# Deeper software pipeline for the two-layer graph kernel: row-form scores on 32-column matmul tiles, block order fetch, reloaded inputs, and new pool sizes and step times

A Trainium2 kernel in Tile, reviewed for correctness before it was run.

## The reference

~~~python
import numpy as np
import jax
import jax.numpy as jnp
def _softmax(x, axis=-1):
    return jax.nn.softmax(x, axis=axis)
def _gelu(x):
    return jax.nn.gelu(x, approximate=True)
def _silu(x):
    return jax.nn.silu(x)
def _sigmoid(x):
    return jax.nn.sigmoid(x)
def _layernorm(x, axis=-1, eps=1e-5):
    m = jnp.mean(x, axis=axis, keepdims=True)
    v = jnp.var(x, axis=axis, keepdims=True)
    return (x - m) / jnp.sqrt(v + eps)
def _scatter_add(tgt, idx, src, axis=0):
    return tgt.at[idx].add(src)
def _segment_sum(src, seg, n):
    return jax.ops.segment_sum(src, seg, n)
kernel_name = 'mk_adj_preln_d2_adj_1024_4aee23'
def setup_inputs(seed: int = 0):
    np.random.seed(seed)
    _w = jnp.asarray
    def _rec_inputs():
        import jax
        import jax.numpy as jnp
        _gk = jax.random.key(seed)
        x = -0.0003929 + 0.9999 * jax.random.normal(jax.random.fold_in(_gk, 1), (32, 512, 1024), jnp.float32)
        _a = jax.random.bernoulli(jax.random.fold_in(_gk, 2), 0.015625, (512, 512))
        _a = jnp.logical_or(_a, jnp.swapaxes(_a, -1, -2))
        _a = jnp.logical_or(_a, jnp.eye(512, dtype=bool))
        _af = _a.astype(jnp.float32)
        _af = _af * jax.random.uniform(jax.random.fold_in(_gk, 3), (512, 512), jnp.float32, 0.05, 0.198159)
        adj = _af
        return x, adj
    x, adj = _rec_inputs()
    def _L0_gnn_setup():
        import jax, jax.numpy as jnp
        import numpy as np
        NEG_SLOPE = 0.01
        key = jax.random.key(seed)
        k1, k2, k3, k4, k5 = jax.random.split(key, 5)
        B, C, N, O = (32, 512, 1024, 512)
        x = jax.random.normal(k1, (B, C, N), dtype=jnp.float32)
        wq = jax.random.normal(k2, (C,), dtype=jnp.float32) * (1.0 / np.sqrt(C))
        wk = jax.random.normal(k3, (C,), dtype=jnp.float32) * (1.0 / np.sqrt(C))
        wm = jax.random.normal(k4, (O, C), dtype=jnp.float32) * (1.0 / np.sqrt(C))
        bm = jax.random.normal(k5, (O,), dtype=jnp.float32) * 0.01
        return {'x': x, 'wq': wq, 'wk': wk, 'wm': wm, 'bm': bm}
    _L0_gnn_all = _L0_gnn_setup()
    _L0_gnn_in = {k: v for k, v in _L0_gnn_all.items() if k in ('wq', 'wk', 'bm', )}
    del _L0_gnn_all
    def _L1_gnn_setup():
        import jax, jax.numpy as jnp
        import numpy as np
        DIM = 199
        K_HOP = 3
        def _khop_support(n, k):
            A = np.eye(n, dtype=np.float64)
            idx = np.arange(n)
            A[idx, (idx + 1) % n] = 1.0
            A[(idx + 1) % n, idx] = 1.0
            S = np.linalg.matrix_power(A, k)
            return (S > 0).astype(np.float32)
        key = jax.random.key(seed)
        kx, kk = jax.random.split(key)
        batch, n, f = (256, DIM, 1024)
        x = jax.random.normal(kx, (batch, n, f), dtype=jnp.float32)
        support = jnp.asarray(_khop_support(n, K_HOP))
        limit = float(np.sqrt(6.0 / (n + n)))
        kernel = jax.random.uniform(kk, (n, n), minval=-limit, maxval=limit, dtype=jnp.float32)
        bias = jnp.zeros((f,), dtype=jnp.float32)
        return {'x': x, 'support': support, 'kernel': kernel, 'bias': bias}
    _L1_gnn_all = _L1_gnn_setup()
    _L1_gnn_in = {k: v for k, v in _L1_gnn_all.items() if k in ('bias', )}
    del _L1_gnn_all
    return {
        "x": x,
        "adj": adj,
        "L0_gnn_wq": _L0_gnn_in["wq"],
        "L0_gnn_wk": _L0_gnn_in["wk"],
        "L0_gnn_bm": _L0_gnn_in["bm"],
        "L1_gnn_bias": _L1_gnn_in["bias"],
    }
def reference(x, adj, L0_gnn_wq, L0_gnn_wk, L0_gnn_bm, L1_gnn_bias):
    import jax
    import jax.numpy as jnp
    def _L0_gnn_ref(x, wq, wk, wm, bm):
        import jax, jax.numpy as jnp
        import numpy as np
        NEG_SLOPE = 0.01
        q = jnp.einsum('c,bcn->bn', wq, x)
        k = jnp.einsum('c,bcn->bn', wk, x)
        scores = q[:, None, :] + k[:, :, None]
        scores = jnp.where(scores > 0, scores, NEG_SLOPE * scores)
        att = jax.nn.softmax(scores, axis=-1)
        agg = jnp.einsum('bcn,bmn->bcm', x, att)
        out = jnp.einsum('oc,bcm->bom', wm, agg) + bm[None, :, None]
        return jax.nn.relu(out)
    def _L1_gnn_ref(x, support, kernel, bias):
        import jax, jax.numpy as jnp
        import numpy as np
        DIM = 199
        K_HOP = 3
        def _khop_support(n, k):
            A = np.eye(n, dtype=np.float64)
            idx = np.arange(n)
            A[idx, (idx + 1) % n] = 1.0
            A[(idx + 1) % n, idx] = 1.0
            S = np.linalg.matrix_power(A, k)
            return (S > 0).astype(np.float32)
        W = support * kernel
        out = jnp.einsum('bnf,nm->bmf', x, W)
        out = out + bias
        return out
    h = jnp.maximum(_layernorm(x, axis=-1), 0.0)
    x = x + _L0_gnn_ref(h, L0_gnn_wq, L0_gnn_wk, adj, L0_gnn_bm)
    h = jnp.maximum(_layernorm(x, axis=-1), 0.0)
    x = x + _L1_gnn_ref(h, adj, adj, L1_gnn_bias)
    return x
~~~

## The kernel before

This version passed the check below.

~~~python
from contextlib import ExitStack
import concourse.bass as bass
import concourse.tile as tile
from concourse import mybir
from concourse.bass import ts
from concourse.masks import make_identity, make_lower_triangular, make_upper_triangular
from concourse._compat import with_exitstack
F32 = mybir.dt.float32
BF16 = mybir.dt.bfloat16
U32 = mybir.dt.uint32
AF = mybir.ActivationFunctionType
ALU = mybir.AluOpType
AX = mybir.AxisListType
P = 128
HALF = 512
SLOPE = 0.01
EPS = 1e-5
DATA = 126
SPLIT = 31
ROUND = 12582912.0
FAR = -1.0e30
@with_exitstack
def kernel_body(
    ctx: ExitStack,
    tc: tile.TileContext,
    x: bass.AP,
    adj: bass.AP,
    wq: bass.AP,
    wk: bass.AP,
    bm: bass.AP,
    bias: bass.AP,
    out: bass.AP,
):
    nc = tc.nc
    B, C, N = x.shape
    NC = C // P
    NN = N // P
    NH = N // HALF
    NB = N // DATA + 1
    W = C + 1
    const = ctx.enter_context(tc.tile_pool(name="const", bufs=1))
    xp = ctx.enter_context(tc.tile_pool(name="xp", bufs=4 * NC))
    hp = ctx.enter_context(tc.tile_pool(name="hp", bufs=NC))
    vp = ctx.enter_context(tc.tile_pool(name="vp", bufs=5))
    vsp = ctx.enter_context(tc.tile_pool(name="vsp", bufs=1))
    tp = ctx.enter_context(tc.tile_pool(name="tp", bufs=3))
    gp = ctx.enter_context(tc.tile_pool(name="gp", bufs=2))
    rp = ctx.enter_context(tc.tile_pool(name="rp", bufs=4))
    wp = ctx.enter_context(tc.tile_pool(name="wp", bufs=1))
    sp = ctx.enter_context(tc.tile_pool(name="sp", bufs=2))
    dr = ctx.enter_context(tc.tile_pool(name="dr", bufs=1, space=bass.MemoryType.DRAM))
    ps = ctx.enter_context(tc.tile_pool(name="ps", bufs=2, space=bass.MemoryType.PSUM))
    ps_s = ctx.enter_context(tc.tile_pool(name="ps_s", bufs=1, space=bass.MemoryType.PSUM))
    adjn = gp.tile([P, NC, C], F32, tag="G", name="adjn")
    nc.sync.dma_start(adjn, adj.rearrange("(r p) c -> p r c", p=P))
    wqk = const.tile([P, NC, 2], F32, name="wqk")
    nc.scalar.dma_start(wqk[:, :, 0], wq.rearrange("(c p) -> p c", p=P))
    nc.scalar.dma_start(wqk[:, :, 1], wk.rearrange("(c p) -> p c", p=P))
    bm_sb = const.tile([P, NC], F32, name="bm_sb")
    nc.scalar.dma_start(bm_sb, bm.rearrange("(c p) -> p c", p=P))
    bias_sb = const.tile([P, N], F32, name="bias_sb")
    nc.scalar.dma_start(bias_sb, bias.partition_broadcast(P))
    ident = const.tile([P, P], F32, name="ident")
    make_identity(nc, ident)
    before = const.tile([P, P], F32, name="before")
    make_lower_triangular(nc, before, diag=False)
    mask_b = const.tile([P, P], F32, name="mask_b")
    make_upper_triangular(nc, mask_b, diag=False)
    nc.vector.memset(mask_b[:, 0:1], 1.0)
    mask_a = const.tile([P, P], F32, name="mask_a")
    make_lower_triangular(nc, mask_a, diag=True)
    nc.vector.memset(mask_a[:, 32:33], 1.0)
    ones = const.tile([P, P], F32, name="ones")
    nc.vector.memset(ones, 1.0)
    eps_sb = const.tile([P, 1], F32, name="eps_sb")
    nc.vector.memset(eps_sb, EPS)
    nbm = const.tile([P, NC], F32, name="nbm")
    nc.vector.tensor_scalar(nbm, bm_sb, -1.0, None, ALU.mult)
    vds = [dr.tile([NB * P, W], F32, name=f"vd_{i}") for i in range(2)]
    tds = [dr.tile([NB * P, 2 * W], F32, name=f"td_{i}") for i in range(2)]
    qds = [dr.tile([NN, P], F32, name=f"qd_{i}") for i in range(2)]
    pad = vp.tile([P, W], F32, tag="v", name="pad")
    nc.vector.memset(pad, 0.0)
    nc.vector.memset(pad[:, C : C + 1], FAR)
    for i in range(2):
        for h in range(NB):
            nc.sync.dma_start(vds[i][ts(h, P), :], pad)
    wmT = const.tile([P, NC, C], F32, name="wmT")
    for c in range(NC):
        pt = ps.tile([P, HALF], F32, tag="mm", name=f"pt_{c}")
        for o in range(NC):
            nc.tensor.transpose(pt[:, ts(o, P)], adjn[:, o, ts(c, P)], ident)
        nc.vector.tensor_copy(wmT[:, c, :], pt)
    wsq = const.tile([P, NC, C], F32, name="wsq")
    nc.gpsimd.tensor_tensor(wsq, adjn, adjn, ALU.mult)
    steps = []
    def at(t, f, *args):
        steps.append((t, len(steps), f, args))
    class Batch:
        pass
    def load(s):
        s.x = []
        for c in range(NC):
            t = xp.tile([P, N], F32, tag="x", name=f"x_{s.b}_{c}")
            nc.sync.dma_start(t, x[s.b, ts(c, P), :])
            s.x.append(t)
    def stats(s, layer, c):
        if c == 0:
            s.mv = sp.tile([P, NC, 2], F32, tag=f"mv{layer}", name=f"mv{layer}_{s.b}")
        st = sp.tile([P, NH, 6], F32, tag=f"st{layer}", name=f"st{layer}_{s.b}_{c}")
        for i in range(NH):
            nc.vector.bn_stats(st[:, i, :], s.x[c][:, ts(i, HALF)])
        nc.vector.bn_aggr(s.mv[:, c, :], st.rearrange("p i s -> p (i s)"))
    def norm(s, layer):
        std = sp.tile([P, NC], F32, tag=f"std{layer}", name=f"std{layer}_{s.b}")
        nc.scalar.activation(std, s.mv[:, :, 1], AF.Sqrt, bias=eps_sb)
        s.rstd = sp.tile([P, NC], F32, tag=f"rstd{layer}", name=f"rstd{layer}_{s.b}")
        nc.vector.reciprocal(s.rstd, std)
        s.nmr = sp.tile([P, NC], F32, tag=f"nmr{layer}", name=f"nmr{layer}_{s.b}")
        nc.vector.scalar_tensor_tensor(s.nmr, s.mv[:, :, 0], -1.0, s.rstd, ALU.mult, ALU.mult)
        s.h = []
    def relu(s, layer, c):
        h = hp.tile([P, N], F32, tag=f"h{layer}", name=f"h{layer}_{s.b}_{c}")
        nc.scalar.activation(
            h, s.x[c], AF.Relu, bias=s.nmr[:, c : c + 1], scale=s.rstd[:, c : c + 1]
        )
        s.h.append(h)
        if layer == 0:
            nc.gpsimd.tensor_scalar(
                s.x[c], s.x[c], bm_sb[:, c : c + 1], 1.0, ALU.add, ALU.mult
            )
        else:
            nc.gpsimd.tensor_tensor(s.x[c], s.x[c], bias_sb, ALU.add)
    def scores(s):
        pq = ps_s.tile([P, NN, 2], F32, tag="small", name=f"pq_{s.b}")
        for j in range(NN):
            for c in range(NC):
                nc.tensor.matmul(
                    pq[:, j, :], s.h[c][:, ts(j, P)], wqk[:, c, :],
                    start=(c == 0), stop=(c == NC - 1),
                )
        s.qk = sp.tile([P, 2, NN], F32, tag="qk", name=f"qk_{s.b}")
        nc.vector.tensor_copy(s.qk, pq.rearrange("p j t -> p t j"))
        pr = ps_s.tile([NN, P], F32, tag="small", name=f"pr_{s.b}")
        nc.tensor.transpose(pr, s.qk[:, 0, :], ident)
        qt = sp.tile([NN, P], F32, tag="qt", name=f"qt_{s.b}")
        nc.vector.tensor_copy(qt, pr)
        qd = qds[s.b % 2]
        nc.sync.dma_start(qd, qt)
        s.qrow = wp.tile([P, N], F32, tag="qrow", name=f"qrow_{s.b}")
        nc.sync.dma_start(s.qrow, qd.rearrange("j p -> (j p)").partition_broadcast(P))
    def factors(s):
        qmax = sp.tile([P, 1], F32, tag="qmax", name=f"qmax_{s.b}")
        nc.vector.tensor_reduce(qmax, s.qrow, AX.X, ALU.max)
        s.nq = sp.tile([P, 2], F32, tag="nq", name=f"nq_{s.b}")
        nc.vector.tensor_scalar(s.nq[:, 0:1], qmax, -1.0, None, ALU.mult)
        nc.vector.tensor_scalar(s.nq[:, 1:2], qmax, -SLOPE, None, ALU.mult)
        top = sp.tile([P, NN], F32, tag="top", name=f"top_{s.b}")
        nc.vector.tensor_scalar(top, s.qk[:, 1, :], qmax, 0.0, ALU.add, ALU.max)
        s.B = sp.tile([P, NN], F32, tag="B", name=f"B_{s.b}")
        nc.scalar.activation(s.B, top, AF.Exp, scale=SLOPE - 1.0)
        s.cnt = sp.tile([P, 3, NN], F32, tag="cnt", name=f"cnt_{s.b}")
        s.sgn = sp.tile([P, NN], F32, tag="sgn", name=f"sgn_{s.b}")
    def rank(s, j):
        qc = s.qk[:, 0, j : j + 1]
        junk = wp.tile([P, N], BF16, tag="junk", name=f"junk_{s.b}_{j}")
        first = 0.0
        if j:
            nc.vector.tensor_scalar(
                junk[:, 0 : j * P], s.qrow[:, 0 : j * P], qc, None, ALU.is_le, ALU.add,
                accum_out=s.cnt[:, 0, j : j + 1],
            )
            first = s.cnt[:, 0, j : j + 1]
        nc.vector.tensor_scalar(
            junk[:, j * P :], s.qrow[:, j * P :], qc, first, ALU.is_lt, ALU.add,
            accum_out=s.cnt[:, 1, j : j + 1],
        )
        nc.vector.scalar_tensor_tensor(
            junk[:, ts(j, P)], s.qrow[:, ts(j, P)], qc, before, ALU.is_equal, ALU.mult,
            accum_out=s.cnt[:, 2, j : j + 1],
        )
    def low(s, j):
        junk = wp.tile([P, N], BF16, tag="junk2", name=f"junk2_{s.b}_{j}")
        nc.scalar.activation(
            junk, s.qrow, AF.Sign, bias=s.qk[:, 1, j : j + 1], accum_out=s.sgn[:, j : j + 1]
        )
    def rows_of(rk, name, b):
        t = sp.tile([P, NN], F32, tag="it", name=f"it{name}_{b}")
        nc.vector.tensor_scalar(
            t, rk, 1.0 / DATA, 0.5 / DATA - 0.5, ALU.mult, ALU.add
        )
        nc.vector.tensor_scalar(t, t, ROUND, -ROUND, ALU.add, ALU.add)
        g = sp.tile([P, NN], F32, tag="ig", name=f"ig{name}_{b}")
        nc.vector.scalar_tensor_tensor(g, t, -float(DATA), rk, ALU.mult, ALU.add)
        nc.vector.tensor_scalar(g, g, SPLIT - 0.5, 1.0, ALU.is_gt, ALU.add)
        nc.vector.scalar_tensor_tensor(t, t, 2.0, rk, ALU.mult, ALU.add)
        idx = sp.tile([P, NN], U32, tag=f"idx{name}", name=f"idx{name}_{b}")
        nc.vector.tensor_tensor(idx, t, g, ALU.add)
        return idx
    def to_rows(s):
        rk = sp.tile([P, NN], F32, tag="rk", name=f"rk_{s.b}")
        nc.vector.tensor_tensor(rk, s.cnt[:, 1, :], s.cnt[:, 2, :], ALU.add)
        s.idx = rows_of(rk, "q", s.b)
    def from_rows(s):
        rk = sp.tile([P, NN], F32, tag="rk2", name=f"rk2_{s.b}")
        nc.vector.tensor_scalar(rk, s.sgn, -0.5, N / 2.0, ALU.mult, ALU.add)
        nc.vector.tensor_scalar(rk, rk, ROUND, -ROUND, ALU.add, ALU.add)
        s.idg = rows_of(rk, "r", s.b)
    def value(s, j):
        pv = ps.tile([P, HALF], F32, tag="mm", name=f"pv_{s.b}_{j}")
        for c in range(NC):
            nc.tensor.matmul(
                pv, s.h[c][:, ts(j, P)], wmT[:, c, :], start=(c == 0), stop=(c == NC - 1)
            )
        s.pv[j] = pv
    def spread(s, j):
        v = vp.tile([P, W], F32, tag="v", name=f"v_{s.b}_{j}")
        nc.gpsimd.tensor_copy(v[:, C:W], s.qk[:, 0, j : j + 1])
        nc.scalar.copy(v[:, 0:C], s.pv.pop(j))
        s.v[j] = v
    def scatter(s, j):
        nc.gpsimd.indirect_dma_start(
            vds[s.b % 2][:, :], bass.IndirectOffsetOnAxis(ap=s.idx[:, j : j + 1], axis=0),
            s.v.pop(j)[:, :], None,
        )
    def fetch(s):
        s.vs = vsp.tile([P, NB, W], F32, tag="vs", name=f"vs_{s.b}")
        for h in range(NB):
            g = h // 2 if h % 2 == 0 else NB - 1 - h // 2
            nc.sync.dma_start(s.vs[:, g, :], vds[s.b % 2][ts(g, P), :])
    def weights(s):
        s.w = sp.tile([P, 2, NB], F32, tag="w", name=f"w_{s.b}")
        nc.scalar.activation(s.w[:, 0, :], s.vs[:, :, C], AF.Exp, bias=s.nq[:, 0:1])
        nc.scalar.activation(
            s.w[:, 1, :], s.vs[:, :, C], AF.Exp, bias=s.nq[:, 1:2], scale=SLOPE
        )
        e = sp.tile([P, 2, NB], F32, tag="e", name=f"e_{s.b}")
        nc.vector.memset(e, 0.0)
        for h in range(NB - 2, -1, -1):
            nc.vector.tensor_tensor(
                e[:, 0, h : h + 1], e[:, 0, h + 1 : h + 2], s.w[:, 0, h + 1 : h + 2], ALU.add
            )
        for h in range(1, NB):
            nc.vector.tensor_tensor(
                e[:, 1, h : h + 1], e[:, 1, h - 1 : h], s.w[:, 1, h - 1 : h], ALU.add
            )
        pd = ps_s.tile([P, 2, NB], F32, tag="small", name=f"pd_{s.b}")
        for k, mask in enumerate((mask_a, mask_b)):
            nc.tensor.matmul(pd[:, k, :], mask, s.w[:, k, :], start=True, stop=False)
            nc.tensor.matmul(pd[:, k, :], ones, e[:, k, :], start=False, stop=True)
        s.den = sp.tile([P, 2, NB], F32, tag="den", name=f"den_{s.b}")
        nc.vector.tensor_copy(s.den, pd)
        nc.gpsimd.memset(s.vs[32:33, NB - 1, 0:C], 0.0)
        nc.gpsimd.memset(s.vs[0:1, 0, 0:C], 0.0)
    def stationary(s, i):
        s.sm[i] = []
        for k, (mask, h, row) in enumerate(((mask_a, NB - 1 - i, 32), (mask_b, i, 0))):
            m = sp.tile([P, P], F32, tag="sm", name=f"sm_{s.b}_{i}_{k}", bufs=6)
            nc.vector.tensor_scalar(
                m, mask, s.w[:, k, h : h + 1], ident[:, row : row + 1], ALU.mult, ALU.add
            )
            s.sm[i].append(m)
    def scan(s, i):
        s.pt[i] = []
        for k, h in enumerate((NB - 1 - i, i)):
            p = ps.tile([P, C], F32, tag="sc", name=f"sc_{s.b}_{i}_{k}", bufs=3)
            nc.tensor.matmul(p, s.sm[i][k], s.vs[:, h, 0:C], start=True, stop=True)
            s.pt[i].append(p)
        s.sm.pop(i)
    def sums(s, i):
        for k, h in enumerate((NB - 1 - i, i)):
            t = tp.tile([P, W], F32, tag="t", name=f"t_{s.b}_{i}_{k}")
            if k == 0:
                nc.vector.tensor_copy(t[:, 0:C], s.pt[i][k])
            else:
                nc.scalar.copy(t[:, 0:C], s.pt[i][k])
            if i < NB - 1:
                row, to = (32, h - 1) if k == 0 else (0, h + 1)
                nc.gpsimd.tensor_copy(s.vs[row : row + 1, to, 0:C], t[row : row + 1, 0:C])
            nc.gpsimd.tensor_copy(t[:, C:W], s.den[:, k, h : h + 1])
            nc.sync.dma_start(tds[s.b % 2][ts(h, P), k * W : (k + 1) * W], t)
        s.pt.pop(i)
    def gather(s, j):
        if j % 4 == 0:
            s.g[j // 4] = gp.tile([P, 4, 2 * W], F32, tag="G", name=f"g_{s.b}_{j // 4}")
        nc.gpsimd.indirect_dma_start(
            s.g[j // 4][:, j % 4, :], None,
            tds[s.b % 2][:, :], bass.IndirectOffsetOnAxis(ap=s.idg[:, j : j + 1], axis=0),
        )
    def share(s, i):
        g = s.g[i]
        bb = s.B[:, 4 * i : 4 * i + 4]
        den = sp.tile([P, 4], F32, tag="dn", name=f"dn_{s.b}_{i}")
        nc.vector.tensor_tensor(den, g[:, :, 2 * W - 1], bb, ALU.mult)
        nc.vector.tensor_tensor(den, den, g[:, :, W - 1], ALU.add)
        rd = sp.tile([P, 2, 4], F32, tag="rd", name=f"rd_{s.b}_{i}")
        nc.vector.reciprocal(rd[:, 0, :], den)
        nc.vector.tensor_tensor(rd[:, 1, :], rd[:, 0, :], bb, ALU.mult)
        s.r[i] = []
        for j in range(4):
            r = rp.tile([P, C], F32, tag="r", name=f"r_{s.b}_{i}_{j}")
            nc.scalar.mul(r, g[:, j, 0:C], rd[:, 0, j : j + 1])
            nc.vector.scalar_tensor_tensor(
                r, g[:, j, W : W + C], rd[:, 1, j : j + 1], r, ALU.mult, ALU.add
            )
            s.r[i].append(r)
    def turn(s, i, o):
        pt = ps.tile([P, HALF], F32, tag="tr", name=f"tr_{s.b}_{i}_{o}")
        for j in range(4):
            nc.tensor.transpose(pt[:, ts(j, P)], s.r[i][j][:, ts(o, P)], ident)
        xh = s.x[o][:, ts(i, HALF)]
        nc.vector.scalar_tensor_tensor(xh, pt, nbm[:, o : o + 1], xh, ALU.max, ALU.add)
    def propagate(s, c, i):
        pg = ps.tile([P, HALF], F32, tag="mm", name=f"pg_{s.b}_{c}_{i}")
        for r in range(NC):
            nc.tensor.matmul(
                pg, wsq[:, r, ts(c, P)], s.h[r][:, ts(i, HALF)],
                start=(r == 0), stop=(r == NC - 1),
            )
        s.pg[c, i] = pg
    def finish(s, c, i):
        xh = s.x[c][:, ts(i, HALF)]
        nc.vector.tensor_tensor(xh, xh, s.pg.pop((c, i)), ALU.add)
        if i == NH - 1:
            nc.sync.dma_start(out[s.b, ts(c, P), :], s.x[c])
    T = 76.0
    for b in range(B):
        s = Batch()
        s.b, s.pv, s.v, s.sm, s.pt, s.g, s.r, s.pg = b, {}, {}, {}, {}, {}, {}, {}
        t0 = b * T
        at(t0 - 65, load, s)
        for c in range(NC):
            at(t0 - 52 + 3 * c, stats, s, 0, c)
            at(t0 - 30 + 2 * c, relu, s, 0, c)
        at(t0 - 38, norm, s, 0)
        at(t0 - 17, scores, s)
        at(t0 - 8, factors, s)
        for j in range(NN):
            at(t0 - 7 + 2 * j, rank, s, j)
            at(t0 - 6 + 2 * j, low, s, j)
            at(t0 + 5 * j, value, s, j)
            at(t0 + 5 * j + 4.5, spread, s, j)
            at(t0 + max(5 * j + 5.5, 11 + j), scatter, s, j)
        at(t0 + 9, to_rows, s)
        at(t0 + 11, from_rows, s)
        at(t0 + 46, fetch, s)
        at(t0 + 66, weights, s)
        for i in range(NB):
            at(t0 + 70 + 4.5 * i, stationary, s, i)
            at(t0 + 76.1 + 4.5 * i, scan, s, i)
            at(t0 + 78.5 + 4.5 * i, sums, s, i)
        for j in range(NN):
            at(t0 + 118 + 1.5 * j, gather, s, j)
        for i in range(2):
            at(t0 + 126 + 7 * i, share, s, i)
            for o in range(NC):
                at(t0 + 132 + 7 * i + o, turn, s, i, o)
        for c in range(NC):
            at(t0 + 152 + 2 * c, stats, s, 1, c)
            at(t0 + 162 + 2 * c, relu, s, 1, c)
        at(t0 + 160, norm, s, 1)
        for c in range(NC):
            for i in range(NH):
                u = 2 * c + i
                at(t0 + 195 + 4.1 * u, propagate, s, c, i)
                at(t0 + 199 + 4.1 * u, finish, s, c, i)
    steps.sort(key=lambda e: e[:2])
    with tc.manual_schedule():
        for _, _, f, args in steps:
            f(*args)
_INS = ["x", "adj", "L0_gnn_wq", "L0_gnn_wk", "L0_gnn_bm", "L1_gnn_bias"]
def kernel(**inputs):
    import numpy as _np
    import concourse.bacc as _bacc
    import concourse.tile as _tile
    from concourse import mybir as _mybir
    from concourse.bass_utils import run_bass_kernel_spmd as _run
    nc = _bacc.Bacc("TRN2", target_bir_lowering=False, num_devices=1)
    arrays, args = {}, []
    for name in _INS:
        a = _np.ascontiguousarray(inputs[name])
        arrays[f"in_{name}_dram"] = a
        args.append(
            nc.dram_tensor(f"in_{name}_dram", a.shape, _mybir.dt.from_np(a.dtype), kind="ExternalInput").ap()
        )
    shape = inputs["x"].shape
    args.append(nc.dram_tensor("out_0_dram", shape, _mybir.dt.float32, kind="ExternalOutput").ap())
    with _tile.TileContext(nc) as tc:
        kernel_body(tc, *args)
    r = _run(nc, [arrays], core_ids=[0])
    return r.results[0]["out_0_dram"]
~~~

## The change

The version stretches each batch over more steps and sets a new start interval, so that ranking, scattering, scanning and propagating of several batches overlap. The input rows are loaded once for the first layer norm and again shortly before the residual add, which frees the long-lived x buffers. The q and k scores are made directly as rows by 32-column matmuls into four partition quadrants, and transposes then give the column form. The sorted value blocks are fetched in groups of three, ordered so that a group can be reused as soon as the scan has passed it, and the gathered rows are scaled in place.

~~~diff
--- before.py
+++ after.py
@@ -16,10 +16,12 @@
 SLOPE = 0.01
 EPS = 1e-5
 DATA = 126
 SPLIT = 31
+QUAD = 32
 ROUND = 12582912.0
 FAR = -1.0e30
+ORDER = (4, 3, 5, 2, 6, 1, 7, 0, 8)
 @with_exitstack
 def kernel_body(
     ctx: ExitStack,
     tc: tile.TileContext,
@@ -36,25 +38,27 @@
     NC = C // P
     NN = N // P
     NH = N // HALF
     NB = N // DATA + 1
+    NQ = N * QUAD // P
     W = C + 1
     const = ctx.enter_context(tc.tile_pool(name="const", bufs=1))
-    xp = ctx.enter_context(tc.tile_pool(name="xp", bufs=4 * NC))
+    xp = ctx.enter_context(tc.tile_pool(name="xp", bufs=5))
+    yp = ctx.enter_context(tc.tile_pool(name="yp", bufs=7))
     hp = ctx.enter_context(tc.tile_pool(name="hp", bufs=NC))
     vp = ctx.enter_context(tc.tile_pool(name="vp", bufs=5))
-    vsp = ctx.enter_context(tc.tile_pool(name="vsp", bufs=1))
-    tp = ctx.enter_context(tc.tile_pool(name="tp", bufs=3))
+    vsp = ctx.enter_context(tc.tile_pool(name="vsp", bufs=5))
+    tp = ctx.enter_context(tc.tile_pool(name="tp", bufs=4))
     gp = ctx.enter_context(tc.tile_pool(name="gp", bufs=2))
-    rp = ctx.enter_context(tc.tile_pool(name="rp", bufs=4))
     wp = ctx.enter_context(tc.tile_pool(name="wp", bufs=1))
     sp = ctx.enter_context(tc.tile_pool(name="sp", bufs=2))
     dr = ctx.enter_context(tc.tile_pool(name="dr", bufs=1, space=bass.MemoryType.DRAM))
     ps = ctx.enter_context(tc.tile_pool(name="ps", bufs=2, space=bass.MemoryType.PSUM))
     ps_s = ctx.enter_context(tc.tile_pool(name="ps_s", bufs=1, space=bass.MemoryType.PSUM))
     adjn = gp.tile([P, NC, C], F32, tag="G", name="adjn")
     nc.sync.dma_start(adjn, adj.rearrange("(r p) c -> p r c", p=P))
-    wqk = const.tile([P, NC, 2], F32, name="wqk")
+    wqk = const.tile([P, NC, QUAD], F32, name="wqk")
+    nc.vector.memset(wqk, 0.0)
     nc.scalar.dma_start(wqk[:, :, 0], wq.rearrange("(c p) -> p c", p=P))
     nc.scalar.dma_start(wqk[:, :, 1], wk.rearrange("(c p) -> p c", p=P))
     bm_sb = const.tile([P, NC], F32, name="bm_sb")
     nc.scalar.dma_start(bm_sb, bm.rearrange("(c p) -> p c", p=P))
@@ -77,9 +81,9 @@
     nbm = const.tile([P, NC], F32, name="nbm")
     nc.vector.tensor_scalar(nbm, bm_sb, -1.0, None, ALU.mult)
     vds = [dr.tile([NB * P, W], F32, name=f"vd_{i}") for i in range(2)]
     tds = [dr.tile([NB * P, 2 * W], F32, name=f"td_{i}") for i in range(2)]
-    qds = [dr.tile([NN, P], F32, name=f"qd_{i}") for i in range(2)]
+    qds = [dr.tile([P // QUAD, NQ], F32, name=f"qd_{i}") for i in range(2)]
     pad = vp.tile([P, W], F32, tag="v", name="pad")
     nc.vector.memset(pad, 0.0)
     nc.vector.memset(pad[:, C : C + 1], FAR)
     for i in range(2):
@@ -103,8 +107,14 @@
         for c in range(NC):
             t = xp.tile([P, N], F32, tag="x", name=f"x_{s.b}_{c}")
             nc.sync.dma_start(t, x[s.b, ts(c, P), :])
             s.x.append(t)
+    def reload(s, c):
+        t = yp.tile([P, N], F32, tag="y", name=f"y_{s.b}_{c}")
+        nc.sync.dma_start(t, x[s.b, ts(c, P), :])
+        s.x[c] = t
+    def shift(s, c):
+        nc.gpsimd.tensor_scalar(s.x[c], s.x[c], bm_sb[:, c : c + 1], 1.0, ALU.add, ALU.mult)
     def stats(s, layer, c):
         if c == 0:
             s.mv = sp.tile([P, NC, 2], F32, tag=f"mv{layer}", name=f"mv{layer}_{s.b}")
         st = sp.tile([P, NH, 6], F32, tag=f"st{layer}", name=f"st{layer}_{s.b}_{c}")
@@ -119,46 +129,50 @@
         s.nmr = sp.tile([P, NC], F32, tag=f"nmr{layer}", name=f"nmr{layer}_{s.b}")
         nc.vector.scalar_tensor_tensor(s.nmr, s.mv[:, :, 0], -1.0, s.rstd, ALU.mult, ALU.mult)
         s.h = []
     def relu(s, layer, c):
-        h = hp.tile([P, N], F32, tag=f"h{layer}", name=f"h{layer}_{s.b}_{c}")
+        h = hp.tile(
+            [P, N], F32, tag=f"h{layer}", name=f"h{layer}_{s.b}_{c}", bufs=NC + 1 - layer
+        )
         nc.scalar.activation(
             h, s.x[c], AF.Relu, bias=s.nmr[:, c : c + 1], scale=s.rstd[:, c : c + 1]
         )
         s.h.append(h)
-        if layer == 0:
-            nc.gpsimd.tensor_scalar(
-                s.x[c], s.x[c], bm_sb[:, c : c + 1], 1.0, ALU.add, ALU.mult
-            )
-        else:
+        if layer == 1:
             nc.gpsimd.tensor_tensor(s.x[c], s.x[c], bias_sb, ALU.add)
     def scores(s):
-        pq = ps_s.tile([P, NN, 2], F32, tag="small", name=f"pq_{s.b}")
-        for j in range(NN):
-            for c in range(NC):
+        pq = ps_s.tile([P, NQ], F32, tag="small", name=f"pq_{s.b}")
+        for c in range(NC):
+            for g in range(P // QUAD):
                 nc.tensor.matmul(
-                    pq[:, j, :], s.h[c][:, ts(j, P)], wqk[:, c, :],
+                    pq[ts(g, QUAD), :], wqk[:, c, :], s.h[c][:, ts(g, NQ)],
                     start=(c == 0), stop=(c == NC - 1),
                 )
+        s.qr = sp.tile([P, NQ], F32, tag="qr", name=f"qr_{s.b}", bufs=1)
+        nc.vector.tensor_copy(s.qr, pq)
+        qd = qds[s.b % 2]
+        nc.sync.dma_start(qd, s.qr[0:P:QUAD, :])
+        s.qrow = wp.tile([P, N], F32, tag="qrow", name=f"qrow_{s.b}")
+        nc.sync.dma_start(s.qrow, qd.rearrange("g n -> (g n)").partition_broadcast(P))
+    def columns(s):
+        pr = ps_s.tile([P, NQ // P, P], F32, tag="small", name=f"pr_{s.b}")
+        for i in range(NQ // P):
+            nc.tensor.transpose(pr[:, i, :], s.qr[:, ts(i, P)], ident)
         s.qk = sp.tile([P, 2, NN], F32, tag="qk", name=f"qk_{s.b}")
-        nc.vector.tensor_copy(s.qk, pq.rearrange("p j t -> p t j"))
-        pr = ps_s.tile([NN, P], F32, tag="small", name=f"pr_{s.b}")
-        nc.tensor.transpose(pr, s.qk[:, 0, :], ident)
-        qt = sp.tile([NN, P], F32, tag="qt", name=f"qt_{s.b}")
-        nc.vector.tensor_copy(qt, pr)
-        qd = qds[s.b % 2]
-        nc.sync.dma_start(qd, qt)
-        s.qrow = wp.tile([P, N], F32, tag="qrow", name=f"qrow_{s.b}")
-        nc.sync.dma_start(s.qrow, qd.rearrange("j p -> (j p)").partition_broadcast(P))
+        for t in range(2):
+            nc.vector.tensor_copy(
+                s.qk[:, t, :].rearrange("p (g i) -> p g i", i=NQ // P),
+                pr.rearrange("p i (g r) -> p g i r", r=QUAD)[:, :, :, t],
+            )
     def factors(s):
         qmax = sp.tile([P, 1], F32, tag="qmax", name=f"qmax_{s.b}")
         nc.vector.tensor_reduce(qmax, s.qrow, AX.X, ALU.max)
         s.nq = sp.tile([P, 2], F32, tag="nq", name=f"nq_{s.b}")
         nc.vector.tensor_scalar(s.nq[:, 0:1], qmax, -1.0, None, ALU.mult)
         nc.vector.tensor_scalar(s.nq[:, 1:2], qmax, -SLOPE, None, ALU.mult)
         top = sp.tile([P, NN], F32, tag="top", name=f"top_{s.b}")
         nc.vector.tensor_scalar(top, s.qk[:, 1, :], qmax, 0.0, ALU.add, ALU.max)
-        s.B = sp.tile([P, NN], F32, tag="B", name=f"B_{s.b}")
+        s.B = sp.tile([P, NN], F32, tag="B", name=f"B_{s.b}", bufs=4)
         nc.scalar.activation(s.B, top, AF.Exp, scale=SLOPE - 1.0)
         s.cnt = sp.tile([P, 3, NN], F32, tag="cnt", name=f"cnt_{s.b}")
         s.sgn = sp.tile([P, NN], F32, tag="sgn", name=f"sgn_{s.b}")
     def rank(s, j):
@@ -193,9 +207,9 @@
         g = sp.tile([P, NN], F32, tag="ig", name=f"ig{name}_{b}")
         nc.vector.scalar_tensor_tensor(g, t, -float(DATA), rk, ALU.mult, ALU.add)
         nc.vector.tensor_scalar(g, g, SPLIT - 0.5, 1.0, ALU.is_gt, ALU.add)
         nc.vector.scalar_tensor_tensor(t, t, 2.0, rk, ALU.mult, ALU.add)
-        idx = sp.tile([P, NN], U32, tag=f"idx{name}", name=f"idx{name}_{b}")
+        idx = sp.tile([P, NN], U32, tag=f"idx{name}", name=f"idx{name}_{b}", bufs=3)
         nc.vector.tensor_tensor(idx, t, g, ALU.add)
         return idx
     def to_rows(s):
         rk = sp.tile([P, NN], F32, tag="rk", name=f"rk_{s.b}")
@@ -223,18 +237,24 @@
             vds[s.b % 2][:, :], bass.IndirectOffsetOnAxis(ap=s.idx[:, j : j + 1], axis=0),
             s.v.pop(j)[:, :], None,
         )
     def fetch(s):
-        s.vs = vsp.tile([P, NB, W], F32, tag="vs", name=f"vs_{s.b}")
-        for h in range(NB):
-            g = h // 2 if h % 2 == 0 else NB - 1 - h // 2
-            nc.sync.dma_start(s.vs[:, g, :], vds[s.b % 2][ts(g, P), :])
+        for i in range(0, NB, 3):
+            t = vsp.tile([P, 3, W], F32, tag="vs", name=f"vs_{s.b}_{i}")
+            for n in range(3):
+                h = ORDER[i + n]
+                s.vs[h] = t[:, n, :]
+                nc.sync.dma_start(t[:, n, :], vds[s.b % 2][ts(h, P), :])
+            s.vq.append(t[:, :, C])
     def weights(s):
         s.w = sp.tile([P, 2, NB], F32, tag="w", name=f"w_{s.b}")
-        nc.scalar.activation(s.w[:, 0, :], s.vs[:, :, C], AF.Exp, bias=s.nq[:, 0:1])
-        nc.scalar.activation(
-            s.w[:, 1, :], s.vs[:, :, C], AF.Exp, bias=s.nq[:, 1:2], scale=SLOPE
-        )
+        q = sp.tile([P, NB], F32, tag="q", name=f"q_{s.b}")
+        for i, t in enumerate(s.vq):
+            for n in range(3):
+                h = ORDER[3 * i + n]
+                nc.vector.tensor_copy(q[:, h : h + 1], t[:, n : n + 1])
+        nc.scalar.activation(s.w[:, 0, :], q, AF.Exp, bias=s.nq[:, 0:1])
+        nc.scalar.activation(s.w[:, 1, :], q, AF.Exp, bias=s.nq[:, 1:2], scale=SLOPE)
         e = sp.tile([P, 2, NB], F32, tag="e", name=f"e_{s.b}")
         nc.vector.memset(e, 0.0)
         for h in range(NB - 2, -1, -1):
             nc.vector.tensor_tensor(
@@ -249,10 +269,10 @@
             nc.tensor.matmul(pd[:, k, :], mask, s.w[:, k, :], start=True, stop=False)
             nc.tensor.matmul(pd[:, k, :], ones, e[:, k, :], start=False, stop=True)
         s.den = sp.tile([P, 2, NB], F32, tag="den", name=f"den_{s.b}")
         nc.vector.tensor_copy(s.den, pd)
-        nc.gpsimd.memset(s.vs[32:33, NB - 1, 0:C], 0.0)
-        nc.gpsimd.memset(s.vs[0:1, 0, 0:C], 0.0)
+        nc.gpsimd.memset(s.vs[NB - 1][32:33, 0:C], 0.0)
+        nc.gpsimd.memset(s.vs[0][0:1, 0:C], 0.0)
     def stationary(s, i):
         s.sm[i] = []
         for k, (mask, h, row) in enumerate(((mask_a, NB - 1 - i, 32), (mask_b, i, 0))):
             m = sp.tile([P, P], F32, tag="sm", name=f"sm_{s.b}_{i}_{k}", bufs=6)
@@ -263,21 +283,18 @@
     def scan(s, i):
         s.pt[i] = []
         for k, h in enumerate((NB - 1 - i, i)):
             p = ps.tile([P, C], F32, tag="sc", name=f"sc_{s.b}_{i}_{k}", bufs=3)
-            nc.tensor.matmul(p, s.sm[i][k], s.vs[:, h, 0:C], start=True, stop=True)
+            nc.tensor.matmul(p, s.sm[i][k], s.vs[h][:, 0:C], start=True, stop=True)
             s.pt[i].append(p)
         s.sm.pop(i)
     def sums(s, i):
         for k, h in enumerate((NB - 1 - i, i)):
             t = tp.tile([P, W], F32, tag="t", name=f"t_{s.b}_{i}_{k}")
-            if k == 0:
-                nc.vector.tensor_copy(t[:, 0:C], s.pt[i][k])
-            else:
-                nc.scalar.copy(t[:, 0:C], s.pt[i][k])
+            nc.scalar.copy(t[:, 0:C], s.pt[i][k])
             if i < NB - 1:
                 row, to = (32, h - 1) if k == 0 else (0, h + 1)
-                nc.gpsimd.tensor_copy(s.vs[row : row + 1, to, 0:C], t[row : row + 1, 0:C])
+                nc.gpsimd.tensor_copy(s.vs[to][row : row + 1, 0:C], t[row : row + 1, 0:C])
             nc.gpsimd.tensor_copy(t[:, C:W], s.den[:, k, h : h + 1])
             nc.sync.dma_start(tds[s.b % 2][ts(h, P), k * W : (k + 1) * W], t)
         s.pt.pop(i)
     def gather(s, j):
@@ -297,9 +314,9 @@
         nc.vector.reciprocal(rd[:, 0, :], den)
         nc.vector.tensor_tensor(rd[:, 1, :], rd[:, 0, :], bb, ALU.mult)
         s.r[i] = []
         for j in range(4):
-            r = rp.tile([P, C], F32, tag="r", name=f"r_{s.b}_{i}_{j}")
+            r = g[:, j, 0:C]
             nc.scalar.mul(r, g[:, j, 0:C], rd[:, 0, j : j + 1])
             nc.vector.scalar_tensor_tensor(
                 r, g[:, j, W : W + C], rd[:, 1, j : j + 1], r, ALU.mult, ALU.add
             )
@@ -322,49 +339,54 @@
         xh = s.x[c][:, ts(i, HALF)]
         nc.vector.tensor_tensor(xh, xh, s.pg.pop((c, i)), ALU.add)
         if i == NH - 1:
             nc.sync.dma_start(out[s.b, ts(c, P), :], s.x[c])
-    T = 76.0
+    T = 80.0
     for b in range(B):
         s = Batch()
         s.b, s.pv, s.v, s.sm, s.pt, s.g, s.r, s.pg = b, {}, {}, {}, {}, {}, {}, {}
+        s.vs, s.vq = {}, []
         t0 = b * T
-        at(t0 - 65, load, s)
-        for c in range(NC):
-            at(t0 - 52 + 3 * c, stats, s, 0, c)
-            at(t0 - 30 + 2 * c, relu, s, 0, c)
-        at(t0 - 38, norm, s, 0)
-        at(t0 - 17, scores, s)
-        at(t0 - 8, factors, s)
+        at(t0 - 18, load, s)
+        for c in range(NC):
+            at(t0 + 0 + 3 * c, stats, s, 0, c)
+            at(t0 + 32 + 2.6 * c, relu, s, 0, c)
+        at(t0 + 16, norm, s, 0)
+        at(t0 + 45, scores, s)
+        at(t0 + 48, columns, s)
+        at(t0 + 66, factors, s)
         for j in range(NN):
-            at(t0 - 7 + 2 * j, rank, s, j)
-            at(t0 - 6 + 2 * j, low, s, j)
-            at(t0 + 5 * j, value, s, j)
-            at(t0 + 5 * j + 4.5, spread, s, j)
-            at(t0 + max(5 * j + 5.5, 11 + j), scatter, s, j)
-        at(t0 + 9, to_rows, s)
-        at(t0 + 11, from_rows, s)
-        at(t0 + 46, fetch, s)
-        at(t0 + 66, weights, s)
+            at(t0 + 67 + 3.2 * j, rank, s, j)
+            at(t0 + 67 + 3.2 * j, low, s, j)
+            at(t0 + 80 + 4.4 * j, value, s, j)
+            at(t0 + 84.5 + 4.4 * j, spread, s, j)
+            at(t0 + 96 + max(1.5 * j, 4.4 * j - 9), scatter, s, j)
+        at(t0 + 93, to_rows, s)
+        at(t0 + 95, from_rows, s)
+        at(t0 + 125, fetch, s)
+        at(t0 + 150, weights, s)
         for i in range(NB):
-            at(t0 + 70 + 4.5 * i, stationary, s, i)
-            at(t0 + 76.1 + 4.5 * i, scan, s, i)
-            at(t0 + 78.5 + 4.5 * i, sums, s, i)
+            at(t0 + 153 + 8.2 * i, stationary, s, i)
+            at(t0 + 160 + 8.2 * i, scan, s, i)
+            at(t0 + 162 + 8.2 * i, sums, s, i)
         for j in range(NN):
-            at(t0 + 118 + 1.5 * j, gather, s, j)
+            at(t0 + 240 + 1.5 * j, gather, s, j)
+        for c in range(NC):
+            at(t0 + 232 + 4 * c, reload, s, c)
+            at(t0 + 250 + 3 * c, shift, s, c)
         for i in range(2):
-            at(t0 + 126 + 7 * i, share, s, i)
+            at(t0 + 260 + 9 * i, share, s, i)
             for o in range(NC):
-                at(t0 + 132 + 7 * i + o, turn, s, i, o)
-        for c in range(NC):
-            at(t0 + 152 + 2 * c, stats, s, 1, c)
-            at(t0 + 162 + 2 * c, relu, s, 1, c)
-        at(t0 + 160, norm, s, 1)
+                at(t0 + 265 + 9 * i + 1.5 * o, turn, s, i, o)
+        for c in range(NC):
+            at(t0 + 276 + 3 * c, stats, s, 1, c)
+            at(t0 + 290 + 2.6 * c, relu, s, 1, c)
+        at(t0 + 288, norm, s, 1)
         for c in range(NC):
             for i in range(NH):
                 u = 2 * c + i
-                at(t0 + 195 + 4.1 * u, propagate, s, c, i)
-                at(t0 + 199 + 4.1 * u, finish, s, c, i)
+                at(t0 + 302 + 4.4 * u, propagate, s, c, i)
+                at(t0 + 306 + 4.4 * u, finish, s, c, i)
     steps.sort(key=lambda e: e[:2])
     with tc.manual_schedule():
         for _, _, f, args in steps:
             f(*args)
~~~

## The check

The check is the build for the chip, then a run in the instruction-level simulator with its race detector on. The run must end, and the outputs must be finite and agree with the reference within bounds. The ways it can end:

A. it passes
B. a data race: two accesses to the same memory (SBUF, PSUM or DRAM) that nothing orders, a PSUM bank conflict among them
C. a semaphore race: a wait that different increments can meet, or an increment or clear that is not ordered with a wait and can change what the wait sees
D. deadlock or hang: instructions wait on each other for ever, whether the build finds the cycle, the simulator stops, or the run times out
E. NaN or inf turns up in an output or on the way
F. wrong values: finite, but they differ from the reference by more than the check allows
G. a read of memory that was never written or still holds another tile's data, or an access out of bounds
H. the build refuses the kernel: no space, an operand or instruction that the hardware rules do not allow, or a check of the builder such as low-precision accumulation
I. the chip stops the program with an error

## The review, before the run

**Score layout.** `wqk` is zeroed across 32 columns before the two DMAs fill columns 0 and 1.
- Each matmul writes `pq[ts(g, QUAD), :]`, 32 partitions by 256 columns, so all 128 partitions of `pq` are written before the copy to `qr`.
- The loop keeps four accumulation groups open in one bank. The Trainium skill (PSUM — Partial Sum Buffer) says a first matmul clears written-bits only for the bank and quadrants it writes, so the groups are independent.
- Row 32g holds q for nodes 256g to 256g+255. `s.qr[0:P:QUAD, :]` therefore flattens into node order.
- In `columns`, `pr[n, i, 32g+t]` is node 256g+128i+n, so j = 2g+i. That matches `"p (g i) -> p g i"`.
- `qrow` and `qk` both come from `qr`, so the equality test in `rank` stays exact.

**SBUF space.** The large pools drop from about 182 KB to about 176 KB per partition. `qr` replaces `qt`, and the other additions are small. PSUM uses 2 (`mm`) + 3 (`sc`) + 2 (`tr`) + 1 (`small`) = 8 banks.

**Slots, as offsets from t0.**
- x: last read 39.8, next load 62.
- y: seven slots. The tightest reuse is the reload at 244, onto a tile stored at 230.4.
- h0: last `value` 110.8, next `relu` 112. h1: 332.8 against 370.
- vs: five slots, three taken per batch. The next fetch, at 205, needs one old group, (4,3,5), whose last scan is i=5 at 201.
- v: the spread at 106.5 reuses the tile scattered at 96.
- nq: needed at 150, its slot is retaken at 226. B: needed at 269, retaken at 386 with four slots.
- den: needed at 227.6; the next batch at 230 has a second slot.
- qk: needed at 115.3; the next batch takes the other slot at 128.
- G: turns end at 278.5, next gather 320.
- `small`: each use is consumed inside its own function.

**Tag `mm`.** Propagation of batch b-3 now overlaps `value` of batch b.
- Order: u4 79.6, value0 80, finish4 83.6, u5 84.0, value1 84.4, spread0 84.5, finish5 88.
- At 84.4 three tiles are wanted from two slots. TensorE must wait for `spread0`, which comes later in the code but runs on ScalarE.
- `spread0` needs only value0, `qk` (written at 48), a free v slot and earlier GpSimd and ScalarE work. Nothing between 84.4 and 84.5 makes it depend on value1, so there is no cycle.
- The pattern repeats at 88.8/88.9 and 93.2/93.3, with the same answer.
- The earlier version already had such a wait. `share(1)` at 133 needed four `r` slots still to be read by turns at 134 and 135, and it passed.

**DRAM buffers.** Scatters end at 117.8 and the fetch is at 125. `sums` end at 227.6 and the gather starts at 240. Reuse of `vds` and `tds` is two batches away, and Tile tracks these tiles.

**In-place rows.** `r = g[:, j, 0:C]` covers columns 0 to 511. The denominators sit at columns 512 and 1025 and are never overwritten. ScalarE, VectorE and TensorE touch each row in tracked order.

**Residual.** Reload (232 to 244), shift (250 to 259) and turn (from 265) give x + bm + max(agg, -bm), as before. Layer-1 stats for each c come after that row's second turn.

**Fetch and weights.** `ORDER` is a permutation of 0 to 8. Every column of `q` is written before the two Exp calls.

**Least trusted.** The matmul output at partition 96 with no explicit tile position comes first. The Trainium skill (TensorE: Matmul & The Clock Gate) lists start partitions 0/32/64/96 and ties the column tile to the output, so it should be accepted. The partition-strided DMA read of `qr` and the three-tile demand on `mm` come next.

A 0.71, B 0.02, C 0.01, D 0.08, E 0.02, F 0.04, G 0.02, H 0.09, I 0.01

Forecast: A

## The result

The version passed the check.

## An earlier try

An earlier version of this change deadlocked:

~~~text
DeadlockException: Deadlock detected!
Tile B_2_953 (needed by I-954, InstActivation from kernel.py::177) is waiting for a slot of tag 'B' of pool 'sp' (bufs=2); all of that tag's slots are held by B_0_265, B_1_513.
If the tiles on a line above must be live at the same time, raise bufs= for their tag or give some of them another tag.
  line 412, in kernel: with _tile.TileContext(nc) as tc:
~~~

From that version to this one:

~~~diff
--- before.py
+++ after.py
@@ -108,12 +108,10 @@
             t = xp.tile([P, N], F32, tag="x", name=f"x_{s.b}_{c}")
             nc.sync.dma_start(t, x[s.b, ts(c, P), :])
             s.x.append(t)
-    def reload(s):
-        s.x = []
-        for c in range(NC):
-            t = yp.tile([P, N], F32, tag="y", name=f"y_{s.b}_{c}")
-            nc.sync.dma_start(t, x[s.b, ts(c, P), :])
-            s.x.append(t)
+    def reload(s, c):
+        t = yp.tile([P, N], F32, tag="y", name=f"y_{s.b}_{c}")
+        nc.sync.dma_start(t, x[s.b, ts(c, P), :])
+        s.x[c] = t
     def shift(s, c):
         nc.gpsimd.tensor_scalar(s.x[c], s.x[c], bm_sb[:, c : c + 1], 1.0, ALU.add, ALU.mult)
     def stats(s, layer, c):
@@ -173,7 +171,7 @@
         nc.vector.tensor_scalar(s.nq[:, 1:2], qmax, -SLOPE, None, ALU.mult)
         top = sp.tile([P, NN], F32, tag="top", name=f"top_{s.b}")
         nc.vector.tensor_scalar(top, s.qk[:, 1, :], qmax, 0.0, ALU.add, ALU.max)
-        s.B = sp.tile([P, NN], F32, tag="B", name=f"B_{s.b}")
+        s.B = sp.tile([P, NN], F32, tag="B", name=f"B_{s.b}", bufs=4)
         nc.scalar.activation(s.B, top, AF.Exp, scale=SLOPE - 1.0)
         s.cnt = sp.tile([P, 3, NN], F32, tag="cnt", name=f"cnt_{s.b}")
         s.sgn = sp.tile([P, NN], F32, tag="sgn", name=f"sgn_{s.b}")
@@ -210,7 +208,7 @@
         nc.vector.scalar_tensor_tensor(g, t, -float(DATA), rk, ALU.mult, ALU.add)
         nc.vector.tensor_scalar(g, g, SPLIT - 0.5, 1.0, ALU.is_gt, ALU.add)
         nc.vector.scalar_tensor_tensor(t, t, 2.0, rk, ALU.mult, ALU.add)
-        idx = sp.tile([P, NN], U32, tag=f"idx{name}", name=f"idx{name}_{b}")
+        idx = sp.tile([P, NN], U32, tag=f"idx{name}", name=f"idx{name}_{b}", bufs=3)
         nc.vector.tensor_tensor(idx, t, g, ALU.add)
         return idx
     def to_rows(s):
@@ -370,11 +368,11 @@
             at(t0 + 153 + 8.2 * i, stationary, s, i)
             at(t0 + 160 + 8.2 * i, scan, s, i)
             at(t0 + 162 + 8.2 * i, sums, s, i)
-        at(t0 + 230, reload, s)
         for j in range(NN):
             at(t0 + 240 + 1.5 * j, gather, s, j)
         for c in range(NC):
-            at(t0 + 246 + 2 * c, shift, s, c)
+            at(t0 + 232 + 4 * c, reload, s, c)
+            at(t0 + 250 + 3 * c, shift, s, c)
         for i in range(2):
             at(t0 + 260 + 9 * i, share, s, i)
             for o in range(NC):
~~~

## Which parts matter

Each of these was run through the same check:

- the change without its part at lines 197 to 254 (from `idx = sp.tile([P, NN], U32, tag=f"idx{name}", name=f"idx{name}_{b}")`) of the kernel before: was refused by the build ("AssertionError: matmul contraction dimension (K) mismatch: lhsT has 128, rhs has 9 /   line 405, in kernel: kernel_body(tc, *args) /   line 386, in kernel_body: f(*args)")

## Why

**Slot lifetimes against the start interval.** Taken in code order, a tag with n slots and one tile per batch must satisfy n × T ≥ the span from first write to last read, or the next writer stands before the reader that frees its slot. `B` is the case a run decides.
- Before the change, `B` was written at t0-8 and last read by `share` at t0+133, a span of 141. Two slots at T = 76 gave 152.
- Now it is written at 66 and last read at 269, a span of 203. Two slots at `T = 80.0` give only 160, and `bufs=4` gives 320. By this count three slots would also do (240); not run.

**The earlier try.** The waiter is the Exp activation that writes B of batch 2, at 226. The holders are B_0, last read at 269, and B_1, last read at 349, both later in code. The activation sits on ScalarE, which takes its queue in order. Behind it stand `nc.scalar.copy(t[:, 0:C], s.pt[i][k])` of batch 0's last `sums` at 227.6, and then `nc.scalar.mul` in `share`. Batch 0's gathers need those sums, and its `share` needs the gathers. So B_0 waits for work queued behind its own waiter. This path is read from the code; the message names the tile, the activation that needs it and the holders, not the path.

**The two other repairs in that step.** They were not run apart.
- Reloading four `y` tiles at 230 asked for eight live tiles from seven slots. The previous batch's first store, at 230.4, stood later on the same sync queue. With `at(t0 + 232 + 4 * c, reload, s, c)` the fourth reload, at 244, follows that store. The old order would probably have been a second cycle.
- `idxr` lives from 95 to 250.5, a span of 155.5, so two slots (160) fit by this count. `bufs=3` looks like margin.

**Waiting is not enough for a cycle.** On tag `mm`, `value` 1 at 84.4 precedes `spread` 0 at 84.5, which frees the slot. TensorE waits for ScalarE, but nothing `spread` 0 needs stands behind `value` 1. The pass agrees.

**`vs` with five slots.** `ORDER` puts blocks 4, 3 and 5 in one group, whose last scan is at 201, before the next fetch at 205. In plain order the group 0, 1, 2 would stay in use until 225.6, so the fetch would have to wait if slots are reused in turn; from a free pool it could take the slot of the group 3, 4, 5, whose last scan is also at 201. Neither was run.

**PSUM groups in `scores`.** Four accumulation groups stay open in one bank, each on its own 32 partitions: `pq[ts(g, QUAD), :]`. Each start clears written-bits only for its own quadrant. With outputs sharing a quadrant, a later group's start would clear an earlier group's bits and lose its partial sums. `nc.vector.memset(wqk, 0.0)` keeps the 30 spare columns from being read unwritten. Neither slip was run.

**Layout coupling.** Leaving out the part at lines 197 to 254 was refused with "lhsT has 128, rhs has 9". With the old three-dimensional `vs`, `s.vs[h][:, 0:C]` picks partition h, so the 9 blocks become the contraction dimension. That run shows `fetch` and `scan` must change together. It does not test `ORDER`, the idx slots or the gathered `q` alone.

**In-place rows.** `r = g[:, j, 0:C]` stops before the denominators at columns 512 and 1025.

## On a chip

The pass leaves open the real speed of the new step times, for which nothing is shown, and the numeric margin of the Exp and Sqrt steps. The latter rests on the Trainium skill (ScalarE: Activation LUTs), which says the tables are approximations and not fp32-exact, and advises measuring where accuracy matters.

## The review in hindsight

The forecast was right. The deciding step was the slot table, worked with start offsets for most of the long-lived tags; `idxr`, `sm`, `sc`, `tr` and `t` are not in it. Its line "B: needed at 269, retaken at 386 with four slots" covers the very tag on which the earlier try locked up.

The `mm` argument was also sound. It found a wait on work that comes later in code and asked whether the releasing instruction depends on the waiter, rather than calling every such wait a deadlock.

One gap is in the space check, though its comparison with the version that passed is sound. "The large pools drop from about 182 KB to about 176 KB" counts neither `const` nor `sp`, and is in units of 1000 bytes (176 KB is about 172 KiB). It was never set against the roughly 208 KiB usable per partition. Adding about 23 KiB of `const` and about 4 KiB for `sm` and `qr` brings the new version to roughly 199 KiB. The small `sp` tiles come on top. That fits, but with less room than the quoted figure alone suggests.

## What to carry to other kernels

When a pipeline is stretched over more steps, recompute for every per-batch tile the span from first write to last read and compare it with slots × start interval; where a tag has several tiles per batch, count the live tiles instead. Small tiles that the change does not otherwise touch need this too: `B` fitted two slots at a span of 141 and locked up at 203. Where, under `tc.manual_schedule()`, a slot is wanted before its release in code order, follow the releasing instruction's queue, its inputs and the slots it waits for: it is a cycle if they lead back to the waiter or to work queued behind it. When a tile becomes a list of tiles, change every indexing use with it, since the same brackets then pick a different dimension.
